# A change to a kernel

A Trainium2 kernel in Tile for eight cores. Each change is traced through the code before it is run; then its result is given, and at the end why.

## The inputs

From the reference program:

~~~python
kernel_name = 'mk_flamingo_gated_d1_seqx_r4_ca9f71'
~~~

The reference program's inputs, by name, type and shape, before any split over the cores:

~~~text
x: bfloat16 [4, 512, 256]
ctx_512: bfloat16 [4, 1601, 128]
g_xattn: bfloat16 [1]
g_ffn: bfloat16 [1]
L0_xattn_Wk: bfloat16 [256, 256]
L0_xattn_bk: bfloat16 [256]
L0_xattn_Wq: bfloat16 [256, 256]
L0_xattn_bq: bfloat16 [256]
L0_xattn_Wv: bfloat16 [256, 256]
L0_xattn_bv: bfloat16 [256]
L0_xattn_Wck: bfloat16 [128, 256]
L0_xattn_bck: bfloat16 [256]
L0_xattn_Wcq: bfloat16 [256, 256]
L0_xattn_bcq: bfloat16 [256]
L0_xattn_Wcv: bfloat16 [128, 256]
L0_xattn_bcv: bfloat16 [256]
L0_xattn_Wp: bfloat16 [256, 256]
L0_xattn_bp: bfloat16 [256]
L0_ffn_sg: bfloat16 [704, 256]
L0_ffn_su: bfloat16 [704, 256]
L0_ffn_sd: bfloat16 [256, 704]
L0_ffn_rg: bfloat16 [7, 704, 256]
L0_ffn_ru: bfloat16 [7, 704, 256]
L0_ffn_rd: bfloat16 [7, 256, 704]
L0_ffn_wr: bfloat16 [7, 256]
L0_ffn_rb: bfloat16 [7]
~~~

## The kernel

This version passes the check below.

~~~python
from concourse import mybir
import concourse.bass as bass
from concourse.masks import make_identity
from concourse.kernels.custom_comms.mesh import tile_mesh_allgather_device
BF = mybir.dt.bfloat16
F32 = mybir.dt.float32
F16 = mybir.dt.float16
U32 = mybir.dt.uint32
AF = mybir.ActivationFunctionType
OP = mybir.AluOpType
PSUM = bass.MemoryType.PSUM
T = 512
C = 256
CC = 128
S = 1601
NCH = 13
SP = NCH * 128
I = 704
E = 7
EPS = 1e-5
MOFF = [0, 128, 256, 384, 512, 576]
def input_shard_spec():
    b = ("core_a", "core_b")
    return {"x": (b, None, None), "ctx_512": (b, None, None)}
def kernel(tc, ins, outs):
    nc = tc.nc
    v, sc, gp, te, sy = nc.vector, nc.scalar, nc.gpsimd, nc.tensor, nc.sync
    x = ins["x"][0]
    ctx = ins["ctx_512"][0]
    W = {k[9:]: a[:] for k, a in ins.items() if k.startswith("L0_xattn_")}
    Fw = {k[7:]: a[:] for k, a in ins.items() if k.startswith("L0_ffn_")}
    out = outs[0][:]
    par_v = nc.vector.partition_id() % 2
    import contextlib
    with contextlib.ExitStack() as st:
        def pool(name, bufs, space=None):
            kw = {"space": space} if space else {}
            return st.enter_context(tc.tile_pool(name=name, bufs=bufs, **kw))
        cp = pool("const", 1)
        wp = pool("work", 2)
        pp = pool("probs", 4)
        hp = pool("hid", 4)
        psS = pool("psS", 2, PSUM)
        psV = pool("psV", 1, PSUM)
        psG = pool("psG", 2, PSUM)
        psD = pool("psD", 1, PSUM)
        def ct(shape, dt, name):
            return cp.tile(shape, dt, name=name)
        xp = ct([128, 2, 2, C], BF, "xp")
        sy.dma_start(out=xp[:], in_=x.rearrange("(a p two) c -> p a two c", two=2, p=128))
        ctxT = ct([128, 1, SP], BF, "ctxT")
        sy.dma_start(out=ctxT[:, :, 0:1600], in_=ctx[0:1600, :], transpose=True)
        v.memset(ctxT[:, :, 1600:SP], 0.0)
        sy.dma_start(out=ctxT[:, 0, 1600:1601], in_=ctx[1600:1601, :].rearrange("a c -> c a"))
        xa = ct([128, 4, C], BF, "xa")
        sy.dma_start(out=xa[:], in_=x.rearrange("(a p) c -> p a c", p=128))
        def load_w(eng, name, k):
            t = ct([128, k, C], BF, "w_" + name)
            eng.dma_start(out=t[:], in_=W[name].rearrange("(k p) o -> p k o", p=128))
            return t
        bcol = ct([128, 4, 2], BF, "bcol")
        def load_b(eng, i, n):
            eng.dma_start(out=bcol[:, i, :], in_=W[n].rearrange("(k p) -> p k", p=128))
        Wck = load_w(sc, "Wck", 1)
        Wcq = load_w(sc, "Wcq", 2)
        load_b(sc, 0, "bcq")
        Wcv = load_w(sc, "Wcv", 1)
        Wk = load_w(sy, "Wk", 2)
        Wv = load_w(sy, "Wv", 2)
        Wq = load_w(sy, "Wq", 2)
        Wp = load_w(sy, "Wp", 2)
        identf = ct([128, 128], F32, "identf")
        make_identity(nc, identf[:])
        ident = ct([128, 128], F16, "ident")
        v.tensor_copy(ident[:], identf[:])
        half = ct([128, 4], F32, "halfc")
        v.memset(half[:], -0.5)
        hm = ct([128, 8, 1], F16, "hm")
        hmf = ct([128, 8], F32, "hmf")
        gp.memset(hmf[:], 1.0)
        gp.affine_select(out=hmf[:], in_=hmf[:], compare_op=OP.is_ge, fill=0.0, base=0,
                         pattern=[[-16, 8]], channel_multiplier=1)
        gp.affine_select(out=hmf[:], in_=hmf[:], compare_op=OP.is_ge, fill=0.0, base=15,
                         pattern=[[16, 8]], channel_multiplier=-1)
        v.tensor_copy(hm[:, :, 0], hmf[:])
        m2 = ct([128, 2, 64], BF, "m2")
        v.memset(m2[:], 1.0)
        gp.affine_select(out=m2[:], in_=m2[:], compare_op=OP.is_ge, fill=0.0, base=0,
                         pattern=[[1, 2], [2, 64]], channel_multiplier=-1)
        mask = ct([128, 1, 64], BF, "mask")
        v.tensor_copy(mask[:], m2[:, bass.ds(par_v, 1), :])
        iota8 = ct([128, 8], F32, "iota8")
        gp.iota(iota8[:], pattern=[[1, 8]], base=0, channel_multiplier=0,
                allow_small_or_imprecise_dtypes=True)
        Vc = ct([128, NCH, 16, 17], F16, "Vc")
        v.memset(Vc[:, 0:12, :, 16:17], 1.0)
        v.memset(Vc[:, 12, :, :], 0.0)
        v.memset(Vc[0:65, 12, :, 16:17], 1.0)
        Vs = ct([128, 4, 16, 17], F16, "Vs")
        v.memset(Vs[:, :, :, 16:17], 1.0)
        pz = ct([128, 8, 128], BF, "pz")
        v.memset(pz[:], 0.0)
        gT, uT, dT = [], [], []
        for e in range(E + 1):
            g_s = Fw["sg"] if e == 0 else Fw["rg"][e - 1]
            u_s = Fw["su"] if e == 0 else Fw["ru"][e - 1]
            d_s = Fw["sd"] if e == 0 else Fw["rd"][e - 1]
            g = ct([128, 2, I], BF, f"gT{e}")
            u = ct([128, 2, I], BF, f"uT{e}")
            d = ct([128, 6, C], BF, f"dT{e}")
            sy.dma_start(out=g[:], in_=g_s, transpose=True)
            sy.dma_start(out=u[:], in_=u_s, transpose=True)
            sy.dma_start(out=d[:, 0:5, :], in_=d_s[:, 0:640], transpose=True)
            sy.dma_start(out=d[:, 5:6, :], in_=d_s[:, 576:704], transpose=True)
            gT.append(g)
            uT.append(u)
            dT.append(d)
        def rstd_of(var, n):
            r = wp.tile([128, n], F32, name="rstd")
            ve = wp.tile([128, n], F32, name="ve")
            v.tensor_scalar(ve[:], var, EPS, None, OP.add)
            gp.tensor_tensor(r[:], ve[:], half[:, 0:n], OP.pow)
            return r
        def layernorm(dst, src, n):
            mv = wp.tile([128, n, 2], F32, name=f"mv{n}")
            for i in range(n):
                bs = wp.tile([128, 6], F32, name="bs")
                v.bn_stats(bs[:], src[:, i, :])
                v.bn_aggr(mv[:, i, :], bs[:])
            r = rstd_of(mv[:, :, 1], n)
            for i in range(n):
                v.tensor_scalar(dst[:, i, :], src[:, i, :], mv[:, i, 0:1], r[:, i:i + 1],
                                OP.subtract, OP.mult)
        xo = ct([128, 2, C], BF, "xo")
        v.tensor_copy(xo[:].unsqueeze(2), xp[:, :, bass.ds(par_v, 1), :])
        ho = ct([128, 2, C], F16, "ho")
        layernorm(ho, xo, 2)
        hoT = ct([128, 2, 256], F16, "hoT")
        for k in range(2):
            pt = psG.tile([128, 1024], F16, name="pt", tag="gu")
            for i in range(2):
                te.transpose(pt[:, 128 * i:128 * i + 128], ho[:, i, 128 * k:128 * k + 128], ident[:])
            v.tensor_copy(hoT[:, k, :], pt[:, 0:256])
        bcolf = ct([128, 4, 2], F32, "bcolf")
        v.tensor_copy(bcolf[:, 0:1], bcol[:, 0:1])
        Qc = ct([128, 2, 2, 8, 128], F16, "Qc")
        Qs = ct([128, 2, 2, 8, 128], F16, "Qs")
        def queries(Q, Wx, bi, g):
            ps = psG.tile([128, 512], F32, name="psq", tag="gu")
            for k in range(2):
                te.matmul(ps[:, 0:256], lhsT=Wx[:, k, 128 * g:128 * g + 128], rhs=hoT[:, k, :],
                          start=(k == 0), stop=(k == 1))
            qb = wp.tile([128, 2, 128], F16, name="qb")
            for a in range(2):
                v.tensor_scalar(qb[:, a], ps[:, 128 * a:128 * a + 128], bcolf[:, bi, g:g + 1], None, OP.add)
                (gp if a else v).tensor_tensor(Q[:, g, a], qb[:, a:a + 1, :].to_broadcast([128, 8, 128]),
                                               hm[:].to_broadcast([128, 8, 128]), OP.mult)
        KcT = ct([128, 2, SP], F16, "KcT")
        def cross_keys(g, eng):
            for j in range(0, SP, 512):
                n = min(512, SP - j)
                ps = psG.tile([128, 512], F32, name="psk", tag="gu")
                te.matmul(ps[:, 0:n], lhsT=Wck[:, 0, 128 * g:128 * g + 128],
                          rhs=ctxT[:, 0, j:j + n], start=True, stop=True)
                if eng is sc:
                    sc.copy(KcT[:, g, j:j + n], ps[:, 0:n])
                else:
                    v.tensor_copy(KcT[:, g, j:j + n], ps[:, 0:n])
                yield
        def cross_values(eng_of):
            for j in range(0, NCH, 2):
                ps = psG.tile([128, 512], F32, name="psv", tag="gu")
                n = min(2, NCH - j)
                for i in range(n):
                    te.matmul(ps[:, 256 * i:256 * i + 256], lhsT=ctxT[:, 0, 128 * (j + i):128 * (j + i) + 128],
                              rhs=Wcv[:, 0, :], start=True, stop=True)
                r = 65 if j == 12 else 128
                src = ps[0:r, 0:256 * n].rearrange("p (j h d) -> p (j h) d", j=n, h=16)
                dst = Vc[0:r, j:j + n, :, 0:16].rearrange("p j h d -> p (j h) d")
                if eng_of(j // 2) is sc:
                    sc.copy(dst, src)
                else:
                    v.tensor_copy(dst, src)
                yield
        for _ in cross_keys(0, sc):
            pass
        queries(Qc, Wcq, 0, 0)
        load_b(gp, 1, "bq")
        load_b(gp, 2, "bv")
        load_b(gp, 3, "bcv")
        brow = ct([128, C], BF, "brow")
        gp.dma_start(out=brow[:], in_=W["bp"].partition_broadcast(128))
        gts = ct([128, 2], BF, "gts")
        gp.dma_start(out=gts[:, 0:1], in_=ins["g_xattn"][:].partition_broadcast(128))
        gp.dma_start(out=gts[:, 1:2], in_=ins["g_ffn"][:].partition_broadcast(128))
        rbb = ct([128, E], BF, "rbb")
        gp.dma_start(out=rbb[:], in_=Fw["rb"].partition_broadcast(128))
        wr = ct([128, C], BF, "wr")
        gp.memset(wr[:], 0.0)
        gp.dma_start(out=wr[0:E, :], in_=Fw["wr"])
        KsT = ct([128, 2, 512], F16, "KsT")
        haT = ct([128, 2, 512], F16, "haT")
        tg = ct([128, 2], F32, "tg")
        tgq = ct([128, 1], F32, "tgq")
        tgh = ct([128, 1], F32, "tgh")
        xb = ct([128, 2, C], F32, "xb")
        wrT = ct([128, 2, 8], F32, "wrT")
        def self_keys(g):
            ps = psG.tile([128, 512], F32, name="psks", tag="gu")
            for k in range(2):
                te.matmul(ps[:], lhsT=Wk[:, k, 128 * g:128 * g + 128], rhs=haT[:, k, :],
                          start=(k == 0), stop=(k == 1))
            v.tensor_copy(KsT[:, g, :], ps[:])
        def setup():
            vals = cross_values(lambda i: v)
            for _ in range(2):
                next(vals)
            yield
            ha = ct([128, 4, C], F16, "ha")
            layernorm(ha, xa, 4)
            next(vals)
            yield
            for k in range(2):
                pt = psG.tile([128, 1024], F16, name="pt", tag="gu")
                for i in range(4):
                    te.transpose(pt[:, 128 * i:128 * i + 128], ha[:, i, 128 * k:128 * k + 128], ident[:])
                v.tensor_copy(haT[:, k, :], pt[:, 0:512])
                yield
            next(vals)
            v.tensor_copy(bcolf[:, 1:4], bcol[:, 1:4])
            queries(Qs, Wq, 1, 0)
            yield
            self_keys(0)
            next(vals)
            yield
            for j in range(4):
                ps = psG.tile([128, 512], F32, name="psvs", tag="gu")
                for k in range(2):
                    te.matmul(ps[:, 0:256], lhsT=haT[:, k, 128 * j:128 * j + 128], rhs=Wv[:, k, :],
                              start=(k == 0), stop=(k == 1))
                v.tensor_copy(Vs[:, j, :, 0:16], ps[:, 0:256].rearrange("p (h d) -> p h d", h=16))
                next(vals, None)
                yield
            queries(Qc, Wcq, 0, 1)
            yield
            for _ in cross_keys(1, v):
                yield
            queries(Qs, Wq, 1, 1)
            self_keys(1)
            yield
            sc.activation(tg[:], gts[:], AF.Tanh)
            v.tensor_scalar(tgq[:], tg[:, 1:2], 0.25, None, OP.mult)
            v.tensor_scalar(tgh[:], tg[:, 1:2], 0.5, None, OP.mult)
            bvs = ct([128, 2, 1], F16, "bvs")
            v.tensor_tensor(bvs[:], bcolf[:, 2, :].unsqueeze(2), bcolf[:, 3, :].unsqueeze(2), OP.add)
            bvr = ct([128, 2, 128], F16, "bvr")
            v.tensor_copy(bvr[:], bvs[:].to_broadcast([128, 2, 128]))
            psb = psD.tile([128, 512], F32, name="psb", tag="d")
            for k in range(2):
                te.matmul(psb[:, 0:256], lhsT=bvr[:, k, :], rhs=Wp[:, k, :], start=(k == 0), stop=(k == 1))
            bpf = ct([128, C], F32, "bpf")
            v.tensor_tensor(bpf[:], psb[:, 0:256], brow[:], OP.add)
            for a in range(2):
                v.scalar_tensor_tensor(xb[:, a, :], bpf[:], tg[:, 0:1], xo[:, a, :], OP.mult, OP.add)
            yield
            wrf = ct([128, C], F32, "wrf")
            v.tensor_copy(wrf[:], wr[:])
            pt = psD.tile([128, 512], F32, name="ptw", tag="d")
            for k in range(2):
                te.transpose(pt[:, 128 * k:128 * k + 128], wrf[:, 128 * k:128 * k + 128], identf[:])
            v.tensor_copy(wrT[:], pt[:, 0:256].rearrange("p (k t) -> p k t", k=2)[:, :, 0:8])
        def attention(a, between):
            yT = []
            for g in range(2):
                pv = psV.tile([128, 512], F32, name="pv", tag="pv")
                pvv = pv[:, 0:272].rearrange("p (s h d) -> p s h d", s=2, h=8)
                blocks = [(0, j) for j in range(NCH)]
                blocks[10:10] = [(1, j) for j in range(2 * a + 2)]
                for bi, (s, j) in enumerate(blocks):
                    K, V, Q = (KcT, Vc, Qc) if s == 0 else (KsT, Vs, Qs)
                    part = s == 1 and j == 2 * a + 1
                    diag = s == 1 and j >= 2 * a
                    ps = psS.tile([128, 1024], F32, name="pss", tag="s")
                    if part:
                        te.matmul(ps[:, 0:512], lhsT=K[:, g, 128 * j:128 * j + 128],
                                  rhs=Q[:, g, a, :, 64:128], start=True, stop=True)
                        P = pz
                        sc.activation(P[:, :, 64:128], ps[:, 0:512].rearrange("p (h q) -> p h q", h=8),
                                      AF.Exp, scale=0.25)
                        v.tensor_tensor(P[:, :, 64:128], P[:, :, 64:128], mask[:].to_broadcast([128, 8, 64]), OP.mult)
                    else:
                        for i in range(2):
                            te.matmul(ps[:, 512 * i:512 * i + 512], lhsT=K[:, g, 128 * j:128 * j + 128],
                                      rhs=Q[:, g, a, 4 * i:4 * i + 4, :], start=True, stop=True)
                        P = pp.tile([128, 8, 128], BF, name="P")
                        sc.activation(P[:], ps[:].rearrange("p (h q) -> p h q", h=8), AF.Exp, scale=0.25)
                        if diag:
                            v.tensor_tensor(P[:, :, 0:64], P[:, :, 0:64], mask[:].to_broadcast([128, 8, 64]), OP.mult)
                    for h in range(8):
                        te.matmul(pvv[:, s, h, :], lhsT=P[:, h, :], rhs=V[:, j, 8 * g + h, :],
                                  start=(bi == 0 and h == 0), stop=(bi == len(blocks) - 1 and h == 7),
                                  skip_group_check=True)
                    between()
                rc = wp.tile([128, 2, 8, 1], F32, name="rc")
                v.reciprocal(rc[:], pvv[:, :, :, 16:17])
                yt = wp.tile([128, 2, 8, 16], F32, name="yt")
                v.tensor_tensor(yt[:], pvv[:, :, :, 0:16], rc[:].to_broadcast([128, 2, 8, 16]), OP.mult)
                y = wp.tile([128, 8, 16], F16, name="y")
                v.tensor_tensor(y[:], yt[:, 0], yt[:, 1], OP.add)
                pt = psD.tile([128, 1024], F16, name="pty", tag="d")
                te.transpose(pt[:, 0:128], y[:].rearrange("p h d -> p (h d)"), ident[:])
                yT.append(wp.tile([128, 128], F16, name=f"yT{g}"))
                v.tensor_copy(yT[g][:], pt[:, 0:128])
            return yT
        res = ct([128, 2, C], BF, "res")
        def post(a, yT):
            ps = psD.tile([128, 512], F32, name="psp", tag="d")
            for k in range(2):
                te.matmul(ps[:, 0:256], lhsT=yT[k][:], rhs=Wp[:, k, :], start=(k == 0), stop=(k == 1))
            acc = ct([128, 1, C], F32, f"acc{a}")
            v.scalar_tensor_tensor(acc[:, 0, :], ps[:, 0:256], tg[:, 0:1], xb[:, a, :], OP.mult, OP.add)
            mv = wp.tile([128, 2], F32, name="mv")
            bs = wp.tile([128, 6], F32, name="bs")
            v.bn_stats(bs[:], acc[:, 0, :])
            v.bn_aggr(mv[:], bs[:])
            r = rstd_of(mv[:, 1:2], 1)
            h2 = wp.tile([128, C], F16, name="h2")
            v.tensor_scalar(h2[:], acc[:, 0, :], mv[:, 0:1], r[:], OP.subtract, OP.mult)
            pt = psD.tile([128, 1024], F16, name="pth", tag="d")
            for k in range(2):
                te.transpose(pt[:, 128 * k:128 * k + 128], h2[:, 128 * k:128 * k + 128], ident[:])
            h2T = ct([128, 2, 128], F16, f"h2T{a}")
            v.tensor_copy(h2T[:], pt[:, 0:256].rearrange("p (k t) -> p k t", k=2))
            return acc, h2T, mv, r
        def route(a, acc, mv, r):
            h2 = wp.tile([128, C], F32, name="h2f")
            v.tensor_scalar(h2[:], acc[:, 0, :], mv[:, 0:1], r[:], OP.subtract, OP.mult)
            pt = psD.tile([128, 512], F32, name="ptf", tag="d")
            for k in range(2):
                te.transpose(pt[:, 128 * k:128 * k + 128], h2[:, 128 * k:128 * k + 128], identf[:])
            h2Tf = wp.tile([128, 2, 128], F32, name="h2Tf")
            v.tensor_copy(h2Tf[:], pt[:, 0:256].rearrange("p (k t) -> p k t", k=2))
            ps = psD.tile([128, 512], F32, name="psl", tag="d")
            for k in range(2):
                te.matmul(ps[:, 0:8], lhsT=h2Tf[:, k, :], rhs=wrT[:, k, :], start=(k == 0), stop=(k == 1))
            lg = wp.tile([128, 8], F32, name="lg")
            v.memset(lg[:, 7:8], -3.0e38)
            v.tensor_tensor(lg[:, 0:E], ps[:, 0:E], rbb[:], OP.add)
            top = wp.tile([128, 8], F32, name="top")
            v.max(top[:], lg[:])
            ix = wp.tile([128, 8], U32, name="ix")
            v.max_index(ix[:], top[:], lg[:])
            ixf = wp.tile([128, 2], F32, name="ixf")
            v.tensor_copy(ixf[:], ix[:, 0:2])
            dl = wp.tile([128, 1], F32, name="dl")
            v.tensor_tensor(dl[:], top[:, 0:1], top[:, 1:2], OP.subtract)
            th = wp.tile([128, 1], F32, name="th")
            sc.activation(th[:], dl[:], AF.Tanh, scale=0.5)
            w2 = wp.tile([128, 2], F32, name="w2")
            gate = tgq if a == 0 else tgh
            v.tensor_scalar(w2[:, 0:1], th[:], 1.0, gate[:], OP.add, OP.mult)
            v.tensor_scalar(w2[:, 1:2], th[:], -1.0, gate[:], OP.mult, OP.mult)
            v.tensor_tensor(w2[:, 1:2], w2[:, 1:2], gate[:], OP.add)
            o1 = wp.tile([128, 8], F32, name="o1")
            v.tensor_scalar(o1[:], iota8[:], ixf[:, 0:1], w2[:, 0:1], OP.is_equal, OP.mult)
            o2 = wp.tile([128, 8], F32, name="o2")
            v.tensor_scalar(o2[:], iota8[:], ixf[:, 1:2], w2[:, 1:2], OP.is_equal, OP.mult)
            we = ct([128, 8], F32, f"we{a}")
            return we, v.tensor_tensor(we[:], o1[:], o2[:], OP.add).ins
        def ffn_early(a, acc, h2T, we, routed):
            for e in range(E + 1):
                with tc.issue_after(routed):
                    v.memset(dT[e][0:64, 5, :], 0.0)
                hb = hp.tile([128, 6, 128], BF, name="hb")
                for m in range(0, 6, 2):
                    gu = psG.tile([128, 2, 2, 128], F32, name="gu", tag="gu")
                    for q, wt in enumerate((gT[e], uT[e])):
                        for r in range(2):
                            o = MOFF[m + r]
                            for k in range(2):
                                te.matmul(gu[:, q, r, :], lhsT=wt[:, k, o:o + 128], rhs=h2T[:, k, :],
                                          start=(k == 0), stop=(k == 1))
                    t = hp.tile([128, 2, 128], BF, name="t")
                    sc.activation(t[:], gu[:, 0], AF.Tanh, scale=0.5)
                    p = hp.tile([128, 2, 128], BF, name="p")
                    v.scalar_tensor_tensor(p[:], t[:], 1.0, gu[:, 0], OP.add, OP.mult)
                    v.tensor_tensor(hb[:, m:m + 2, :], p[:], gu[:, 1], OP.mult)
                    yield
                dn = psD.tile([128, 512], F32, name="dn", tag="d")
                for m in range(6):
                    te.matmul(dn[:, 0:256], lhsT=hb[:, m, :], rhs=dT[e][:, m, :], start=(m == 0), stop=(m == 5))
                w = tgh[:] if e == 0 else we[:, e - 1:e]
                dst = res[:, a, :] if e == E else acc[:, 0, :]
                v.scalar_tensor_tensor(dst, dn[:, 0:256], w, acc[:, 0, :], OP.mult, OP.add)
                yield
        def ffn_late(a, acc, h2T, we):
            def down(e, hb):
                dn = (psD if e % 2 else psV).tile([128, 512], F32, name="dnb", tag="d" if e % 2 else "pv")
                for m in range(6):
                    te.matmul(dn[:, 0:256], lhsT=hb[:, m, :], rhs=dT[e][:, m, :], start=(m == 0), stop=(m == 5))
                    if m == 2:
                        yield
                w = tg[:, 1:2] if e == 0 else we[:, e - 1:e]
                dst = res[:, a, :] if e == E else acc[:, 0, :]
                v.scalar_tensor_tensor(dst, dn[:, 0:256], w, acc[:, 0, :], OP.mult, OP.add)
                yield
            prev = iter(())
            for e in range(E + 1):
                hb = hp.tile([128, 6, 128], BF, name="hb")
                for m in range(0, 6, 3):
                    gu = psS.tile([128, 2, 4, 128], F32, name="gub", tag="s")
                    for q, wt in enumerate((gT[e], uT[e])):
                        for r in range(3):
                            o = MOFF[m + r]
                            for k in range(2):
                                te.matmul(gu[:, q, r, :], lhsT=wt[:, k, o:o + 128], rhs=h2T[:, k, :],
                                          start=(k == 0), stop=(k == 1))
                    t = hp.tile([128, 3, 128], BF, name="tb")
                    sc.activation(t[:], gu[:, 0, 0:3], AF.Silu)
                    v.tensor_tensor(hb[:, m:m + 3, :], t[:], gu[:, 1, 0:3], OP.mult)
                    next(prev, None)
                prev = down(e, hb)
            for _ in prev:
                pass
        ov = out.rearrange("b (a p two) c -> a p b (two c)", two=2, p=128)
        def share(a):
            every = ct([128, 8, C], BF, f"every{a}")
            tile_mesh_allgather_device(tc, every[:], res[:, a, :], "R p f -> S p R f",
                                       replica_groups=[list(range(8))])
            ev = every[:].rearrange("p (b two) c -> p b (two c)", two=2)
            sy.dma_start(out=ov[a, :, 0:2], in_=ev[:, 0:2])
            sc.dma_start(out=ov[a, :, 2:4], in_=ev[:, 2:4])
        pieces = setup()
        next(pieces)
        def between_a():
            next(pieces, None)
        yA = attention(0, between_a)
        for _ in pieces:
            pass
        acc, h2T, mv, r = post(0, yA)
        we, routed = route(0, acc, mv, r)
        early = ffn_early(0, acc, h2T, we, routed)
        cnt = [0]
        def between_b():
            cnt[0] += 1
            if cnt[0] > 5 and cnt[0] % 6:
                next(early, None)
        yB = attention(1, between_b)
        acc, h2T, mv, r = post(1, yB)
        for _ in early:
            pass
        we, routed = route(1, acc, mv, r)
        with tc.issue_after(routed):
            share(0)
        with tc.manual_schedule(engines={mybir.EngineType.PE}):
            ffn_late(1, acc, h2T, we)
        share(1)
~~~

## The check

Each version is built for the chip and then run in the instruction-level simulator with its race detector on. The run must end, and the outputs must be finite and agree with the reference within bounds. A version can fail by a data race, a semaphore race, a deadlock, NaN or inf, wrong values, a read of memory that it has not written, or a refusal by the build. The simulator fills memory that was never written with NaN and refuses most reads of bytes that still belong to an earlier tile. Tile gives a tile its slot at its first write; tiles of one tag take their slots in the order in which the code first writes them, while other ready work may be reordered; a deadlock over slots is found when the kernel is built.

## Change 1, to the kernel above

~~~diff
--- before.py
+++ after.py
@@ -6,6 +6,7 @@
 F32 = mybir.dt.float32
 F16 = mybir.dt.float16
 U32 = mybir.dt.uint32
+I32 = mybir.dt.int32
 AF = mybir.ActivationFunctionType
 OP = mybir.AluOpType
 PSUM = bass.MemoryType.PSUM
@@ -15,6 +16,8 @@
 S = 1601
 NCH = 13
 SP = NCH * 128
+NEG = -1.0e30
+S_LOW, S_HIGH = 1.0e-25, 1.0e30
 I = 704
 E = 7
 EPS = 1e-5
@@ -46,6 +49,11 @@
         psD = pool("psD", 1, PSUM)
         def ct(shape, dt, name):
             return cp.tile(shape, dt, name=name)
+        made = {}
+        def once(shape, dt, name):
+            if name not in made:
+                made[name] = ct(shape, dt, name)
+            return made[name]
         xp = ct([128, 2, 2, C], BF, "xp")
         sy.dma_start(out=xp[:], in_=x.rearrange("(a p two) c -> p a two c", two=2, p=128))
         ctxT = ct([128, 1, SP], BF, "ctxT")
@@ -100,6 +108,15 @@
         v.memset(Vs[:, :, :, 16:17], 1.0)
         pz = ct([128, 8, 128], BF, "pz")
         v.memset(pz[:], 0.0)
+        mk = ct([128, 2, 128], BF, "mk")
+        v.memset(mk[:, 0, 64:128], 0.0)
+        v.memset(mk[:, 1, 0:64], NEG)
+        v.tensor_scalar(mk[:, 0, 0:64], mask[:, 0, :], 1.0, -NEG, OP.subtract, OP.mult)
+        v.tensor_copy(mk[:, 1, 64:128], mk[:, 0, 0:64])
+        identb = ct([128, 128], BF, "identb")
+        v.tensor_copy(identb[:], identf[:])
+        ones = ct([128, 128], BF, "ones")
+        v.memset(ones[:], 1.0)
         gT, uT, dT = [], [], []
         for e in range(E + 1):
             g_s = Fw["sg"] if e == 0 else Fw["rg"][e - 1]
@@ -271,6 +288,7 @@
             v.tensor_copy(wrT[:], pt[:, 0:256].rearrange("p (k t) -> p k t", k=2)[:, :, 0:8])
         def attention(a, between):
             yT = []
+            ok = wp.tile([128, 2], F32, name="ok")
             for g in range(2):
                 pv = psV.tile([128, 512], F32, name="pv", tag="pv")
                 pvv = pv[:, 0:272].rearrange("p (s h d) -> p s h d", s=2, h=8)
@@ -303,21 +321,88 @@
                     between()
                 rc = wp.tile([128, 2, 8, 1], F32, name="rc")
                 v.reciprocal(rc[:], pvv[:, :, :, 16:17])
+                normalise(a, g, pvv, rc, yT)
+                sm = wp.tile([128, 2, 8, 1], F32, name="sm")
+                v.tensor_scalar(sm[:], pvv[:, :, :, 16:17], S_LOW, None, OP.is_gt)
+                v.scalar_tensor_tensor(sm[:], pvv[:, :, :, 16:17], S_HIGH, sm[:], OP.is_lt, OP.mult)
+                v.tensor_reduce(ok[:, g:g + 1], sm[:].rearrange("p s h o -> p (s h o)"), mybir.AxisListType.X, OP.min)
+            okb = wp.tile([128, 2], BF, name="okb")
+            v.tensor_copy(okb[:], ok[:])
+            ps = psG.tile([128, 512], F32, name="psok", tag="gu")
+            te.matmul(ps[:, 0:2], lhsT=ones[:], rhs=okb[:], start=True, stop=True)
+            bad = ct([128, 2], I32, f"bad{a}")
+            v.tensor_scalar(bad[:], ps[:, 0:2], 127.5, None, OP.is_lt)
+            v.tensor_tensor(bad[:, 0:1], bad[:, 0:1], bad[:, 1:2], OP.max)
+            return yT, bad
+        def normalise(a, g, pvv, rc, yT, pool=psD, tag="d"):
                 yt = wp.tile([128, 2, 8, 16], F32, name="yt")
                 v.tensor_tensor(yt[:], pvv[:, :, :, 0:16], rc[:].to_broadcast([128, 2, 8, 16]), OP.mult)
                 y = wp.tile([128, 8, 16], F16, name="y")
                 v.tensor_tensor(y[:], yt[:, 0], yt[:, 1], OP.add)
-                pt = psD.tile([128, 1024], F16, name="pty", tag="d")
+                pt = pool.tile([128, 1024], F16, name="pty", tag=tag)
                 te.transpose(pt[:, 0:128], y[:].rearrange("p h d -> p (h d)"), ident[:])
-                yT.append(wp.tile([128, 128], F16, name=f"yT{g}"))
+                if len(yT) == g:
+                    yT.append(ct([128, 128], F16, f"yT{a}{g}"))
                 v.tensor_copy(yT[g][:], pt[:, 0:128])
-            return yT
+        def safe_attention(a, yT):
+            nself = 128 * (2 * a + 2)
+            mb_ = wp.tile([128, 2, 512], F32, name="mb")
+            gp.memset(mb_[:], 0.0)
+            gp.affine_select(out=mb_[:], in_=mb_[:], compare_op=OP.is_ge, fill=NEG, base=256 * a,
+                             pattern=[[1, 2], [-1, 512]], channel_multiplier=2)
+            mq = wp.tile([128, 1, 512], F32, name="mq")
+            v.tensor_copy(mq[:], mb_[:, bass.ds(par_v, 1), :])
+            for g in range(2):
+                mx = wp.tile([128, 2, 8, 4], F32, name="mx")
+                v.memset(mx[:], 3.0 * NEG)
+                for h in range(8):
+                    for c, j in enumerate(range(0, 1600, 512)):
+                        n = min(512, S - j)
+                        ps = psG.tile([128, 512], F32, name="psm", tag="gu")
+                        te.matmul(ps[:, 0:n], lhsT=Qc[:, g, a, h, :], rhs=KcT[:, g, j:j + n], start=True, stop=True)
+                        v.tensor_reduce(mx[:, 0, h, c:c + 1], ps[:, 0:n], mybir.AxisListType.X, OP.max)
+                    ps = psG.tile([128, 512], F32, name="psm", tag="gu")
+                    te.matmul(ps[:, 0:nself], lhsT=Qs[:, g, a, h, :], rhs=KsT[:, g, 0:nself], start=True, stop=True)
+                    ms = wp.tile([128, 512], F32, name="ms")
+                    v.tensor_tensor(ms[:, 0:nself], ps[:, 0:nself], mq[:, 0, 0:nself], OP.add)
+                    v.tensor_reduce(mx[:, 1, h, 0:1], ms[:, 0:nself], mybir.AxisListType.X, OP.max)
+                m = wp.tile([128, 2, 8], F32, name="m")
+                v.tensor_reduce(m[:], mx[:], mybir.AxisListType.X, OP.max)
+                md = wp.tile([128, 2, 8, 128], BF, name="md")
+                for s in range(2):
+                    for h in range(8):
+                        v.tensor_scalar(md[:, s, h, :], ident[:], m[:, s, h:h + 1], -1.0, OP.mult, OP.mult)
+                pv = psD.tile([128, 512], F32, name="pvs", tag="d")
+                pvv = pv[:, 0:272].rearrange("p (s h d) -> p s h d", s=2, h=8)
+                blocks = [(0, j) for j in range(NCH)] + [(1, j) for j in range(2 * a + 2)]
+                for bi, (s, j) in enumerate(blocks):
+                    K, V, Q = (KcT, Vc, Qc) if s == 0 else (KsT, Vs, Qs)
+                    diag = s == 1 and j >= 2 * a
+                    ps = psS.tile([128, 1024], F32, name="pss", tag="s")
+                    for i in range(2):
+                        o = ps[:, 512 * i:512 * i + 512]
+                        te.matmul(o, lhsT=K[:, g, 128 * j:128 * j + 128], rhs=Q[:, g, a, 4 * i:4 * i + 4, :],
+                                  start=True, stop=False)
+                        te.matmul(o, lhsT=ones[:], rhs=md[:, s, 4 * i:4 * i + 4, :], start=False, stop=not diag)
+                        if diag:
+                            for h in range(4):
+                                te.matmul(o[:, 128 * h:128 * h + 128], lhsT=identb[:], rhs=mk[:, j - 2 * a, :],
+                                          start=False, stop=(h == 3), skip_group_check=True)
+                    P = pp.tile([128, 8, 128], BF, name="P")
+                    sc.activation(P[:], ps[:].rearrange("p (h q) -> p h q", h=8), AF.Exp, scale=0.25)
+                    for h in range(8):
+                        te.matmul(pvv[:, s, h, :], lhsT=P[:, h, :], rhs=V[:, j, 8 * g + h, :],
+                                  start=(bi == 0 and h == 0), stop=(bi == len(blocks) - 1 and h == 7),
+                                  skip_group_check=True)
+                rc = wp.tile([128, 2, 8, 1], F32, name="rc")
+                v.reciprocal(rc[:], pvv[:, :, :, 16:17])
+                normalise(a, g, pvv, rc, yT, psG, "gu")
         res = ct([128, 2, C], BF, "res")
         def post(a, yT):
             ps = psD.tile([128, 512], F32, name="psp", tag="d")
             for k in range(2):
                 te.matmul(ps[:, 0:256], lhsT=yT[k][:], rhs=Wp[:, k, :], start=(k == 0), stop=(k == 1))
-            acc = ct([128, 1, C], F32, f"acc{a}")
+            acc = once([128, 1, C], F32, f"acc{a}")
             v.scalar_tensor_tensor(acc[:, 0, :], ps[:, 0:256], tg[:, 0:1], xb[:, a, :], OP.mult, OP.add)
             mv = wp.tile([128, 2], F32, name="mv")
             bs = wp.tile([128, 6], F32, name="bs")
@@ -329,7 +414,7 @@
             pt = psD.tile([128, 1024], F16, name="pth", tag="d")
             for k in range(2):
                 te.transpose(pt[:, 128 * k:128 * k + 128], h2[:, 128 * k:128 * k + 128], ident[:])
-            h2T = ct([128, 2, 128], F16, f"h2T{a}")
+            h2T = once([128, 2, 128], F16, f"h2T{a}")
             v.tensor_copy(h2T[:], pt[:, 0:256].rearrange("p (k t) -> p k t", k=2))
             return acc, h2T, mv, r
         def route(a, acc, mv, r):
@@ -365,7 +450,7 @@
             v.tensor_scalar(o1[:], iota8[:], ixf[:, 0:1], w2[:, 0:1], OP.is_equal, OP.mult)
             o2 = wp.tile([128, 8], F32, name="o2")
             v.tensor_scalar(o2[:], iota8[:], ixf[:, 1:2], w2[:, 1:2], OP.is_equal, OP.mult)
-            we = ct([128, 8], F32, f"we{a}")
+            we = once([128, 8], F32, f"we{a}")
             return we, v.tensor_tensor(we[:], o1[:], o2[:], OP.add).ins
         def ffn_early(a, acc, h2T, we, routed):
             for e in range(E + 1):
@@ -434,24 +519,39 @@
         next(pieces)
         def between_a():
             next(pieces, None)
-        yA = attention(0, between_a)
+        yA, badA = attention(0, between_a)
         for _ in pieces:
             pass
-        acc, h2T, mv, r = post(0, yA)
-        we, routed = route(0, acc, mv, r)
-        early = ffn_early(0, acc, h2T, we, routed)
+        early = iter(())
+        state = {}
         cnt = [0]
         def between_b():
+            nonlocal early
             cnt[0] += 1
-            if cnt[0] > 5 and cnt[0] % 6:
+            if cnt[0] == 4:
+                flag = nc.values_load(badA[0:1, 0:1], min_val=0, max_val=1,
+                                      skip_runtime_bounds_check_because="a comparison's 0 or 1")
+                with tc.If(flag > 0):
+                    safe_attention(0, yA)
+                acc, h2T, mv, r = post(0, yA)
+                we, routed = route(0, acc, mv, r)
+                early = ffn_early(0, acc, h2T, we, routed)
+            if cnt[0] > 9:
                 next(early, None)
-        yB = attention(1, between_b)
+        yB, badB = attention(1, between_b)
         acc, h2T, mv, r = post(1, yB)
         for _ in early:
             pass
         we, routed = route(1, acc, mv, r)
         with tc.issue_after(routed):
             share(0)
+        flag = nc.values_load(badB[0:1, 0:1], min_val=0, max_val=1,
+                              skip_runtime_bounds_check_because="a comparison's 0 or 1")
         with tc.manual_schedule(engines={mybir.EngineType.PE}):
             ffn_late(1, acc, h2T, we)
+        with tc.If(flag > 0):
+            safe_attention(1, yB)
+            acc, h2T, mv, r = post(1, yB)
+            we, _ = route(1, acc, mv, r)
+            ffn_late(1, acc, h2T, we)
         share(1)
~~~

### Trace

1. The diff, hunk by hunk.
   - Adds `I32`, `NEG`, `S_LOW`, `S_HIGH`, and the memo helper `once`.
   - Adds constants `mk` [128,2,128], `identb`, `ones` (BF16).
   - `attention` gains `ok`, `sm`, `okb`, a `psok` matmul in psG tag "gu", and `bad{a}` (I32). It returns `yT, bad`.
   - `normalise` is split out with a pool argument. `yT` moves from `wp` to const tiles `yT{a}{g}`.
   - `safe_attention` is new: `mb`, `mq`, `mx`, `ms`, `m`, `md`, with psG, psD and psS tiles.
   - `acc`, `h2T` and `we` go through `once`.
   - The driver defers `post(0)`/`route(0)` to the fourth `between_b` call, and puts two `tc.If(flag > 0)` blocks around the safe path.

2. Space. Const in the old kernel: FFN weights 69632 B; Vc, Vs and pz 11296; Qc and Qs 16384; KcT 6656; `every0/1` 8192; the rest brings it to about 146336 B. Work is about 5376 × 2 = 10752, probs 2048 × 4 = 8192, hid 3328 × 4 = 13312. The sum is 178592. New work tiles are md 4096, mb 4096, mq 2048, ms 2048, mx 256 and small ones: 12736 × 2 = 25472. New const is 512 + 256 + 256 + 64 = 1088; moving `yT` is neutral at 1024. The total is about 205152 B against about 208 KiB, the usable size the Trainium skill's SBUF page gives. The slack is about 7.6 KiB. PSUM has the same tags: psS 2 × 2 banks, psV 1, psG 2, psD 1, so 8 of 8.

3. The constants. `mask` is written by `v.tensor_copy(mask[:], ...)` before `mk`. `(mask - 1) * 1e30` gives 0 or -1e30. The four quarter writes cover all of `mk`: row 0 columns 64:128 and 0:64, row 1 columns 0:64 and 64:128. `identf` exists before `identb`. Nothing is left unwritten.

4. Are the new flag operands legal? `sm` is a compare of a PSUM input. The second op has PSUM in0 and SBUF in1, one PSUM tensor, within the PSUM page's limit of one. `tensor_reduce` runs on the free axis, 16 values, into `ok[:, g:g+1]`; g = 0 and g = 1 fill both columns before `okb` reads them. The matmul sums 128 partitions of 0/1 values in fp32, so a clean run gives exactly 128, and `128 < 127.5` gives 0. `bad` is written to SBUF as I32, both columns, before the max reads them. `ones` was memset earlier.

5. Would an ordinary draw trip the flag? The denominators are sums of exp(0.25·score) over 1601 context keys or at least one self key. The passing kernel is finite with these same inputs and subtracts no maximum. Layernormed inputs and a 16-wide head keep sums far from 1e-25 and 1e30, unless weights are extreme. So the branch should be skipped, and the unsafe result already in `yT` is used.

6. Does `sm` hold `pv` too long? `pvv` is read by the reciprocal, by `normalise`, and by the two `sm` ops. psV has one slot, so the g = 1 `pv` waits for those Vector reads, none of which depends on the next `pv`. No cycle there.

7. The deferred first row block. In attention(1), 13 + 4 = 17 blocks per g give 34 `between_b` calls. Calls 1 to 3 do nothing. Call 4 loads `badA[0:1, 0:1]`, emits the If, then `post(0)`, `route(0)` and creates `early`. Calls 10 to 34 take 25 steps. `ffn_early` has 8 × (3 + 1) = 32 yields, and the 7 left are drained by `for _ in early`. `nonlocal early` binds a kernel local, and the draining loop reads the rebound name. The `acc` and `h2T` inside `between_b` are its own locals, carried by the generator's arguments. None is read unset.

8. Slots at call 4. The live tile is attention(1)'s `pv` in psV. Its block-3 `pss` and `P` have had all readers issued. `safe_attention` puts its own accumulator in psD tag "d" (one slot). Would `normalise` then want a second "d" while `pvs` lives? It is called with `psG, "gu"`, so no. The g = 1 `pvs` follows the last read of the g = 0 one. `post(0)` next takes "d" after `pvs` is finished. `wp` tiles `m`, `mx`, `md` are one per g, with two slots; `ms` cycles two slots, each with a consumer before the third.

9. Contents of the safe path, should it run. `range(0, 1600, 512)` gives 0, 512, 1024, 1536 with n = 512, 512, 512, 65, filling c = 0..3. The self maximum goes in c = 0 and the rest holds -3e30. `ones.T @ md` subtracts m per query, and BF16 rounding of m cancels between numerator and denominator. Mask positions: the affine value 256a + two + 2p - k agrees with `mk` (keys 256a + p, or 256a + 128 + p for index 1; query 256a + 2q + parity). `mk[:, j - 2 * a, :]` takes index 0 and 1. The mask matmuls pass `skip_group_check`, while the full-width pair leaves `stop=False` open on diagonal blocks. Whether a checker objects to the later read is not shown, but it concerns a skipped path. On the chip, all bits of the bank are set by the first matmul, so each adds.

10. `yT` and `once`. In `normalise`, `len(yT) == g` creates const tiles on the first pass; the safe pass has length 2 and rewrites the same tiles, tracked as ordinary hazards before `post` reads them. `once` returns the same `acc1`, `h2T1`, `we1` in the second If, so no second tile contends for a one-slot tag. `mv` and `rstd` take a third allocation there, and by then the first is dead.

11. The tail. `ffn_late(1)` writes `res[:, 1, :]` unconditionally. The If may rewrite it, and `share(1)` comes afterwards and reads it. `share(0)` is issued before the second If and reads only `res[:, 0, :]`, which the If does not touch. Its collective's internals are not printed. Each core's flag is local, and neither If contains a collective, so a differing flag strands no peer. The register loads read `bad` behind Tile's dependency on its Vector writer.

12. Weighing. The riskiest new access is the `values_load`/If pair amid live PSUM accumulation. It is closed by `safe_attention` taking `psD` for `pvs` and `psG` for `pty`, and by `bad` being fully written first. The remaining doubt lies in how If blocks coexist with the mesh collective and in build rules for the unprinted parts. A pass is forecast.

Verdict before the run: it passes the check (chance of passing: 73 in 100).

### Result

The version passed the check.

## Why change 1 passed

A near version deadlocked:

~~~text
concourse.bass_interp.DeadlockException: Deadlock detected!
Tile pv_1106 (needed by I-941, BassTileConditionalBlock from kernel.py::534) is waiting for a slot of tag 'pv' (without tag= or offset=, a tile's tag is its name) of pool 'psV' (bufs=1); all of that tag's slots are held by pv_881.
If the tiles on a line above must be live at the same time, raise bufs= for their tag or give some of them another tag.
Core 0, ins I-1766, InstMatmult from kernel.py::404 deadlocked waiting for instruction I-1356, InstTensorCopy from kernel.py::346 to complete in instruction I-1766
[cut]
~~~

From that version to this one:

~~~diff
--- before.py
+++ after.py
@@ -335,10 +335,10 @@
             v.tensor_tensor(bad[:, 0:1], bad[:, 0:1], bad[:, 1:2], OP.max)
             return yT, bad
-        def normalise(a, g, pvv, rc, yT):
+        def normalise(a, g, pvv, rc, yT, pool=psD, tag="d"):
                 yt = wp.tile([128, 2, 8, 16], F32, name="yt")
                 v.tensor_tensor(yt[:], pvv[:, :, :, 0:16], rc[:].to_broadcast([128, 2, 8, 16]), OP.mult)
                 y = wp.tile([128, 8, 16], F16, name="y")
                 v.tensor_tensor(y[:], yt[:, 0], yt[:, 1], OP.add)
-                pt = psD.tile([128, 1024], F16, name="pty", tag="d")
+                pt = pool.tile([128, 1024], F16, name="pty", tag=tag)
                 te.transpose(pt[:, 0:128], y[:].rearrange("p h d -> p (h d)"), ident[:])
                 if len(yT) == g:
@@ -373,5 +373,5 @@
                     for h in range(8):
                         v.tensor_scalar(md[:, s, h, :], ident[:], m[:, s, h:h + 1], -1.0, OP.mult, OP.mult)
-                pv = psV.tile([128, 512], F32, name="pv", tag="pv")
+                pv = psD.tile([128, 512], F32, name="pvs", tag="d")
                 pvv = pv[:, 0:272].rearrange("p (s h d) -> p s h d", s=2, h=8)
                 blocks = [(0, j) for j in range(NCH)] + [(1, j) for j in range(2 * a + 2)]
@@ -397,5 +397,5 @@
                 rc = wp.tile([128, 2, 8, 1], F32, name="rc")
                 v.reciprocal(rc[:], pvv[:, :, :, 16:17])
-                normalise(a, g, pvv, rc, yT)
+                normalise(a, g, pvv, rc, yT, psG, "gu")
         res = ct([128, 2, C], BF, "res")
         def post(a, yT):
~~~

The riskiest place is the fourth `between_b` call. It runs inside `attention(1, between_b)` and emits `with tc.If(flag > 0): safe_attention(0, yA)`. At that point the g = 0 tile `pv` of `attention(1)` holds the only slot of tag 'pv' (`psV = pool("psV", 1, PSUM)`). Its remaining matmuls and its reciprocal are written after the If.

The near version also took the safe accumulator from `psV`. Its message says that pv_1106, needed by the conditional block I-941, waits for a slot held by pv_881, likely that g = 0 tile. The block needs the slot in order to go on, while the release depends on code that follows it. Likewise I-1766 waits for I-1356, likely a matmul in `post` on `yT` waiting for the arm's copy into it.

`pv = psD.tile([128, 512], F32, name="pvs", tag="d")` keeps the block free of that tag. Every earlier tile of tag "d" has had its last reader written by then: `pty` of `attention(0)`, and `psb` and `ptw` of `setup`, which is drained first. The next, `psp` in `post(0)`, follows the arm. Later, the second If stands after `attention(1)` has ended.

The rule comes from the message: a tile that must be live together with another needs its own slot.

On a chip. No chip run of this version is shown, and a pass in the simulator leaves that open.

The trace in hindsight. The forecast was right. Step 8 decided it: it named the live `pv` in `psV` and the accumulator in `psD`, and step 12 repeated this.

Step 10 is false: "`mv` and `rstd` take a third allocation there". `mv` does, but `rstd` is also made by the two `layernorm` calls, so it is at its fifth. Step 2's "Work is about 5376" is 5408 with each tile padded to 32 bytes, making its total 205216; it still fits.

Step 5 rested on a guess about the inputs' range. The pass settles that the If blocks build beside the collective, step 12's doubt. That the safe arm computes right values remains not run if the flags were 0.

To carry over. When an If is emitted from a callback in the middle of another routine, list the tiles that routine still has to use after it, and check that no tile first written inside the arm needs a slot of the same one-slot tag.
